# A change to a kernel

A Trainium2 kernel in raw Bass. Each change is traced through the code before it is run; then its result is given, and at the end why.

## The inputs

The reference program's inputs, by name, type and shape:

~~~text
L0_attn_x: float32 [8, 512, 128]
L0_attn_norm_w: float32 [128]
L0_attn_in_proj_w: float32 [772, 128]
L0_attn_conv_w: float32 [256, 1, 4]
L0_attn_conv_b: float32 [256]
L0_attn_A_log: float32 [4]
L0_attn_D: float32 [4]
L0_attn_dt_bias: float32 [4]
L0_attn_out_proj_w: float32 [128, 256]
L0_ffn_Wg: float32 [8, 128]
L0_ffn_W1: float32 [8, 512, 128]
L0_ffn_b1: float32 [8, 512]
L0_ffn_Wo: float32 [128, 256]
L0_ffn_bo: float32 [128]
L1_attn_ln_w: float32 [128]
L1_attn_ln_b: float32 [128]
L1_attn_Wh: float32 [128, 512]
L1_attn_bh: float32 [512]
L1_attn_Wqk: float32 [128, 128]
L1_attn_bqk: float32 [128]
L1_attn_qk_w: float32 [4, 128]
L1_attn_qk_b: float32 [4, 128]
L1_attn_rel_table: float32 [32]
L1_attn_Wout: float32 [256, 128]
L1_attn_bout: float32 [128]
L1_ffn_w_gate: int32 [384, 128]
L1_ffn_w_up: int32 [384, 128]
L1_ffn_w_down: int32 [128, 384]
~~~

## The kernel

This version passes the check below. Parts that the changes do not touch are left out, as marked.

~~~python
import concourse.bass as bass
from concourse import mybir
from contextlib import ExitStack
ALU = mybir.AluOpType
ACT = mybir.ActivationFunctionType
AX = mybir.AxisListType
F32 = mybir.dt.float32
F32R = mybir.dt.float32r
BF16 = mybir.dt.bfloat16
I32 = mybir.dt.int32
U32 = mybir.dt.uint32
P = 128
SEQS, TOK = 8, 512
CH = TOK // P
NT = SEQS * CH
HEADS, HD = 4, 64
INNER = HEADS * HD
EXPERTS, HID = 8, 256
GROUP = 32
# ... lines 20 to 28 left out
def build(nc, x_in, vectors, rows, in_wT, W1T, b1, squares, W4, b4, Wff, out):
    ctx = ExitStack()
    with ctx:
        def sb(name, shape, dt=F32):
            return ctx.enter_context(nc.sbuf_tensor(name, shape, dt))
        def sem(name):
            return ctx.enter_context(nc.semaphore(name))
# ... lines 36 to 40 left out
        def bank(b):
            return ps[:, b, :]
        ident = sb("ident", [P, P])
        identb = sb("identb", [P, P], BF16)
        negavg = sb("negavg", [P, P])
        avgrow = sb("avgrow", [1, P])
        cumneg = sb("cumneg", [P, P])
        allneg = sb("allneg", [P, P])
        far4 = sb("far4", [P, HEADS, P], BF16)
        mhalf = sb("mhalf", [P, 2, CH])
        iota8 = sb("iota8", [P, EXPERTS])
        iota8i = sb("iota8i", [P, EXPERTS], I32)
        near = sb("near", [P, P])
        before = sb("before", [P, P])
# ... lines 55 to 60 stand in the diff
        wg_hi = sb("wg_hi", [P, EXPERTS], F32R)
        wg_lo = sb("wg_lo", [P, EXPERTS], F32R)
        columns = sb("columns", [P, 23])
        normw, convb, dskip, lnw, lnb = (columns[:, a:b] for a, b in ((0, 1), (9, 11), (11, 13), (13, 14), (14, 15)))
        convw = columns[:, 1:9].rearrange("p (h k) -> p h k", h=2)
        qkw, qkb = columns[:, 15:19], columns[:, 19:23]
        shared = sb("shared", [P, 296])
        alog, dtb, table = shared[:, 0:4], shared[:, 4:8], shared[0:GROUP, 8:40]
        bo_rows, bout_rows = shared[:, 40:168], shared[:, 168:296]
        out_weights = sb("out_weights", [P, 6, P])
        w_out, w_o, w_att = (out_weights[:, 2 * k:2 * k + 2] for k in range(3))
# ... lines 72 to 87 left out
        add = sb("add", [P, CH, P])
# ... lines 89 to 104 left out
        def sb(name, shape, dt=F32):
            return early.enter_context(nc.sbuf_tensor(name, shape, dt))
        x_shift = sb("x_shift", [P, SEQS, CH])
        x_rstd = sb("x_rstd", [P, SEQS, CH])
        XT_hi = sb("XT_hi", [P, SEQS, TOK], F32R)
        XT_lo = sb("XT_lo", [P, SEQS, TOK], F32R)
        NC = NT * HEADS
        cpartsT = sb("cpartsT", [P, 3, P], BF16)
        dt_t, ecum_t, etail_t, dec_t = (sb(n, [P, SEQS, CH, HEADS]) for n in ("dt_t", "ecum_t", "etail_t", "dec_t"))
        expA = sb("expA", [P, HEADS])
        parts = sb("parts", [P, NT, P], BF16)
# ... lines 116 to 122 stand in the diff
        Bf = sb("Bf", [P, TOK])
        Cf = [sb(f"Cf{k}", [P, TOK]) for k in range(2)]
        taps = [sb("taps", [P, TOK])[:], add[:].rearrange("p c d -> p (c d)"), Z[:].rearrange("p c d -> p (c d)")]
        St = sb("St", [P, INNER])
        Sd = sb("Sd", [P, INNER])
        tails = sb("tails", [P, 8, P])
        ytok = tails[:, 0:4].rearrange("p (k c) d -> p k (c d)", k=2)
        yf = tails[:, 4:8].rearrange("p (k c) d -> p k c d", k=2)
        sm = tails
        assert NC == P
        dtx = sb("dtx", [P, 2, INNER])
        wdtx = sb("wdtx", [P, INNER])
        cparts = wdtx[:, 0:3 * NC // 2].bitcast(BF16).rearrange("p (q n) -> p q n", q=3)
        Btok = sb("Btok", [P, P])
        Edec = sb("Edec", [P, 2, HEADS, P])
        Mdec = Edec
        early.close()
        def sb(name, shape, dt=F32):
            return ctx.enter_context(nc.sbuf_tensor(name, shape, dt))
        lg = sb("lg", [P, CH, EXPERTS])
# ... lines 143 to 145 left out
        ge = sb("ge", [P, 4, CH, EXPERTS + 1])
        gs = sb("gs", [P, 6, CH])
        pick = sb("pick", [P, 2, CH, EXPERTS])
        comb = [sb(f"comb{k}", [P, CH, EXPERTS]) for k in range(2)]
        csum = [sb(f"csum{k}", [P, CH]) for k in range(2)]
        sig = sb("sig", [P, 4, HID])
        gb = sb("gb", [P, 2, EXPERTS, HID])
# ... lines 153 to 166 left out
        x_loaded, w1_loaded, weights_loaded, rel_written, rel_loaded = (
            sem(n) for n in ("x_loaded", "w1_loaded", "weights_loaded", "rel_written", "rel_loaded"))
        consts, zeroed, fillers = sem("consts"), sem("zeroed"), sem("fillers")
        set_v, set_t, set_a, set_g = sem("set_v"), sem("set_t"), sem("set_a"), sem("set_g")
        rows_moved, out_stored = sem("rows_moved"), sem("out_stored")
        zT_stashed = [sem(f"zT_stashed{k}") for k in range(2)]
        add_made, x_new, stats_made, mv_made, scale_made, z_made = (
            sem(n) for n in ("add_made", "x_new", "stats_made", "mv_made", "scale_made", "z_made"))
        zT_made, hi_made, lo_made = sem("zT_made"), sem("hi_made"), sem("lo_made")
        pool_step = sem("pool_step")
        res_made, rstats_made, rmv_made, rrstd_made = (
            sem(n) for n in ("res_made", "rstats_made", "rmv_made", "rrstd_made"))
        fold_made, folded, w1hi_made, w1lo_made, dt_made = (
            sem(n) for n in ("fold_made", "folded", "w1hi_made", "w1lo_made", "dt_made"))
        step_v, step_a = sem("step_v"), sem("step_a")
        expA_made, cum_in_psum, cum_copied, parts_made, partsT_in_psum, shifted_made, wlo_made, resD_made = (
            sem(n) for n in ("expA_made", "cum_in_psum", "cum_copied", "parts_made", "partsT_in_psum", "shifted_made",
                             "wlo_made", "resD_made"))
        xs_made, ladd_made, x_final = sem("xs_made"), sem("ladd_made"), sem("x_final")
        taps_made, conv2_made = sem("A_taps"), sem("A_conv2")
        early_loaded, waited, resA_made, fill_v = sem("early_loaded"), sem("waited"), sem("resA_made"), sem("fill_v")
        proj_made, tap_made, conv_made, bc_made, th_made, xc_made, tz_made, gz_made = (
            sem("A_" + n) for n in ("proj", "tap", "conv", "bc", "th", "xc", "tz", "gz"))
        G_made, T_made, D_made, E_made, M_made, dtx_made, btok_made, wdtx_made = (
            sem("A_" + n) for n in ("G", "T", "D", "E", "M", "dtx", "btok", "wdtx"))
        Y_made, y1_made, y_made, S_made, sd_made, st_made, YT_made, yf_made, yg_made, out_made, z1_made = (
            sem("A_" + n) for n in ("Y", "y1", "y", "S", "sd", "st", "YT", "yf", "yg", "out", "z1"))
        h_made, sig_made, g_made, half_made, acc_made, accT_in_psum, accT_made, moe_made = (
            sem("B_" + n) for n in ("h", "sig", "g", "half", "acc", "accTp", "accT", "moe"))
        logits_made, gate_v, gate_a = sem("B_logits"), sem("B_gate_v"), sem("B_gate_a")
        cproj_made, cact_made, var_made, s1_made, s2_made, lkT_made, lkt_made, att_made = (
            sem("C_" + n) for n in ("proj", "act", "var", "s1", "s2", "lkT", "lkt", "att"))
        kv_made, kvs_made, o_made, og_made, cout_made, cz_made, czb_made = (
            sem("C_" + n) for n in ("kv", "kvs", "o", "og", "out", "cz", "czb"))
        gu_made, sg_made, hf_made, dn_made = (
            sem("D_" + n) for n in ("gu", "sg", "hf", "dn"))
# ... lines 203 to 209 stand in the diff
        def wait_apart(engine, semaphore, value):
            engine.wait_ge(semaphore, value).then_inc(waited, 1)
        @block.sync
        def _(sp):
            def x_pair(j):
                sp.dma_start(X[:].rearrange("p (j two) c d -> p j (two c) d", two=2)[:, j],
                             x_pairs[j].rearrange("(c p) d -> p c d", p=P)).then_inc(x_loaded, 16)
            def w1_pair(j):
                sp.dma_start(w1.rearrange("p (j two) n -> p j two n", two=2)[:, j], w1_pairs[j].rearrange("e p n -> p e n")).then_inc(w1_loaded, 16)
            def stash(i, par):
                sp.wait_ge(hi_made, i + 1)
                sp.dma_start(XT_hi[:, i, :].bitcast(F32), ZT_hi[par][:].bitcast(F32)).then_inc(zT_stashed[par], 16)
                wait_apart(sp, lo_made, i + 1)
                sp.dma_start(XT_lo[:, i, :].bitcast(F32), ZT_lo[par][:].bitcast(F32)).then_inc(zT_stashed[par], 16)
            x_pairs = x_in.rearrange("(j two) t d -> j (two t) d", two=2)
            w1_pairs = W1T.rearrange("(j two) p n -> j two p n", two=2)
            def next_x(j):
                sp.wait_ge(x_loaded, 16 * j)
                x_pair(j)
            def next_w1(j):
                sp.wait_ge(w1_loaded, 16 * j)
# ... lines 231 to 237 stand in the diff
            next_w1(1)
            next_x(2)
            for dst, src in ((out_weights[:], squares.rearrange("k p n -> p k n")), (w4[:], W4), (b4r[:], b4),
                             (wffn_i, Wff)):
                sp.dma_start(dst, src).then_inc(weights_loaded, 16)
            stash(0, 0)
            next_w1(2)
            stash(1, 1)
            next_x(3)
            next_w1(3)
# ... lines 248 to 252 left out
            sp.dma_start(parts_scratch.rearrange("(p q n) -> p q n", q=3, n=P), cpartsT[:]).then_inc(parts_written, 16)
            sp.wait_ge(parts_written, 16)
            sp.dma_start(parts[0:3 * HEADS, :, :], parts_scratch.rearrange("(t r n) -> r t n", r=3 * HEADS, n=P))\
# ... lines 256 to 270 left out
        def _(pool):
            pool.memset(ident[:], 0.0).then_inc(set_g, 1)
            pool.memset(negavg[:], -1.0 / P).then_inc(set_g, 1)
            pool.memset(avgrow[:], 1.0 / P).then_inc(set_g, 1)
            pool.memset(mhalf[:], -0.5).then_inc(set_g, 1)
            pool.memset(allneg[:], -1.0).then_inc(set_g, 1)
            pool.wait_ge(set_g, 5)
            pool.affine_select(out=ident[:], in_=ident[:], compare_op=ALU.not_equal, fill=1.0, base=0,
                               pattern=[[-1, P]], channel_multiplier=1).then_inc(consts, 1)
            pool.affine_select(out=cumneg[:], in_=allneg[:], compare_op=ALU.is_ge, fill=0.0, base=0,
                               pattern=[[1, P]], channel_multiplier=-1).then_inc(consts, 1)
            pool.iota(iota8i[:], pattern=[[1, EXPERTS]], base=0, channel_multiplier=0).then_inc(consts, 1)
# ... lines 283 to 288 stand in the diff
                k = 2 if twice else 1
                wait_apart(pool, mv_made, (n + 1) * CH)
                wait_apart(pool, scale_made, n)
                if twice:
                    wait_apart(pool, xs_made, 2 * (i if stage == 0 else SEQS + i))
                m, v = mv[:, :, 0], mv[:, :, 1]
                pool.tensor_scalar(negmean[:], m, -1.0, None, ALU.mult).then_inc(pool_step, 1)
                pool.tensor_scalar(vars_t[:, 0], v, LN_EPS, None, ALU.add).then_inc(pool_step, 1)
                if twice:
                    eps2 = RMS_EPS if stage == 0 else LN_EPS
                    pool.tensor_scalar(vars_t[:, 1], v, 1.0 + eps2, LN_EPS * eps2, ALU.mult, ALU.add)\
# ... lines 300 to 314 left out
                    pool.tensor_tensor(x_shift[:, i, :], negmean[:], rstds[:, 0], ALU.mult).then_inc(xs_made, 1)
                return done
            def res_scales(stage, i, done):
                n = (stage - 1) * SEQS + i
                wait_apart(pool, rmv_made, (n + 1) * CH)
                wait_apart(pool, rrstd_made, n)
                pool.tensor_scalar(rnegmean[:], rmv[:, :, 0], -1.0, None, ALU.mult).then_inc(pool_step, 1)
                pool.tensor_scalar(rvar[:], rmv[:, :, 1], LN_EPS, None, ALU.add).then_inc(pool_step, 1)
                wait_apart(pool, pool_step, done + 2)
                pool.tensor_tensor(res_rstd[:, i, :], rvar[:], mhalf[:, 0], ALU.pow).then_inc(pool_step, 1)
                wait_apart(pool, pool_step, done + 3)
# ... lines 326 to 332 stand in the diff
            done = SEQS * STEPS[0]
# ... lines 334 to 350 stand in the diff
            for g in range(P // GROUP):
                pool.memset(before[GROUP * g:GROUP * (g + 1), 0:GROUP * (g + 1)], 0.0).then_inc(fillers, 1)
            pool.wait_ge(fillers, 2 + P // GROUP)
            def decayedA(i, c):
                pool.wait_ge(dtx_made, i * CH + c + 1)
                pool.wait_ge(S_made, i * 3 + c)
                pool.tensor_tensor(wdtx[:].rearrange("p (h d) -> p h d", h=HEADS),
                                   dtx[:, c % 2].rearrange("p (h d) -> p h d", h=HEADS),
                                   etail_t[:, i, c, :].unsqueeze(2).to_broadcast([P, HEADS, HD]), ALU.mult)\
                    .then_inc(wdtx_made, 1)
            def convA(i, k):
# ... lines 362 to 367 left out
            def stepA(i, c, par, done, first=False, last=False):
                if c + 1 < CH - 1:
                    decayedA(i, c + 1)
                    pool.wait_ge(st_made, i * 3 + c + 1)
                    pool.tensor_tensor(Sd[:].rearrange("p (h d) -> p h d", h=HEADS),
                                       St[:].rearrange("p (h d) -> p h d", h=HEADS),
                                       dec_t[:, i, c + 1, :].unsqueeze(2).to_broadcast([P, HEADS, HD]), ALU.mult)\
# ... lines 375 to 388 left out
                return done
            def gateA(t, c, par):
                pool.wait_ge(yf_made, 2 * t + 2)
                pool.tensor_tensor(yf[:, c % 2], yf[:, c % 2], gz[par][:, :, cols(c)], ALU.mult).then_inc(yg_made, 1)
            def stageA(i, par, done, first=False, last=False):
                for c in range(CH):
                    done = stepA(i, c, par, done, first, last)
                return done
            for k in range(1, 4):
                convA(0, k)
# ... lines 399 to 405 stand in the diff
                               pattern=[[1, P]], channel_multiplier=-1).then_inc(fillers, 1)
            with pool.Fori(1, SEQS - 2, 2) as i:
                stageA(i, 1, done + (i - 1) * STEPS_RES)
                stageA(i + 1, 0, done + i * STEPS_RES)
            done += (SEQS - 2) * STEPS_RES
            done = stageA(SEQS - 1, 1, done, last=True)
            gateA(NT - 1, CH - 1, 1)
            done = res_scales(1, SEQS - 1, done)
            def stageB(i, done, nxt, first=False):
                for c in range(CH):
                    t = i * CH + c
                    pool.wait_ge(g_made, t * EXPERTS + 4 + BCREDIT)
# ... lines 418 to 421 left out
                    pool.wait_ge(g_made, t * EXPERTS + 8 + BCREDIT)
# ... lines 423 to 476 left out
        def _(act):
            def hi(stage, i, par, free, value):
# ... lines 479 to 481 left out
                act.activation(ZT_hi[par][:], bank(5), ACT.Copy).then_inc(hi_made, 1)
# ... lines 483 to 493 left out
                if tiles[0] == 0:
                    wait_apart(act, rrstd_made, n + 1)
                    wait_apart(act, x_new, n)
                for c in tiles:
                    act.activation(add[:, c], RES[:, i, c], ACT.Identity, bias=res_shift[:, i, c:c + 1],
                                   scale=res_rstd[:, i, c:c + 1]).then_inc(add_made, 1)
            def input_z(i, c, made):
                act.activation(z1[:, c], X[:, i, c], ACT.Identity, bias=x_shift[:, i, c:c + 1],
                               scale=x_rstd[:, i, c:c + 1]).then_inc(made, 1)
            act.wait_ge(early_loaded, 16 * NEARLY)
# ... lines 504 to 509 stand in the diff
            def stage0(i, par, first=False, last=False):
                if not first:
                    act.wait_ge(dt_made, i - 1)
                hi(0, i, par, None if first else zT_stashed[par], (i - par) * 16)
                if not last:
                    z(0, i + 1)
                w1_part(i)
            z(0, 0)
            for par in range(2):
                stage0(par, par, first=True)
            with act.Fori(2, SEQS - 3, 2) as i:
                stage0(i, 0)
# ... lines 522 to 528 stand in the diff
            def tapA(i, half):
                act.wait_ge(proj_made, i * 6 + half + 1)
                act.wait_ge(xc_made, i * 2)
                act.activation(u[:, half], bank(half), ACT.Identity, bias=convb[:, half:half + 1],
                               scale=convw[:, half, 3:4]).then_inc(tap_made, 1)
                if half == 1:
                    act.wait_ge(conv2_made, i * 3)
                    for k in range(1, 4):
                        act.activation(taps[k - 1], bank(1), ACT.Identity,
                                       scale=convw[:, 1, 3 - k:4 - k]).then_inc(taps_made, 1)
            act.wait_ge(set_v, 3)
# ... lines 540 to 544 left out
            act.activation(small(ecum_t), sm[:, 3], ACT.Exp).then_inc(step_a, 1)
            act.activation(small(etail_t), sm[:, 4], ACT.Exp).then_inc(step_a, 1)
            act.activation(small(dec_t), bank(4)[:, 0:NC], ACT.Exp).then_inc(step_a, 1)
# ... lines 548 to 552 left out
            def bcA(i, n, par):
# ... lines 554 to 559 left out
                act.activation((Bf, Cf[par])[n][:], bank(n), ACT.Copy).then_inc(bc_made, 1)
# ... lines 561 to 565 left out
            def decayA(i, c):
# ... lines 567 to 569 left out
                if c < CH - 1:
                    act.wait_ge(dtx_made, i * CH + c + 1)
                    act.wait_ge(S_made, i * 3 + c)
                    act.activation(Btok[:], bank(3)[:, INNER:INNER + P], ACT.Copy).then_inc(btok_made, 1)
            def stepA(i, c, par, first=False, last=False):
                if c < CH - 1:
                    decayA(i, c + 1)
                if c == 0:
# ... lines 578 to 580 left out
                    act.activation(ytok[:, 0], bank(6)[:, 0:INNER], ACT.Copy).then_inc(y_made, 1)
                    act.wait_ge(S_made, i * 3 + 1)
                    act.activation(St[:], bank(7)[:, 0:INNER], ACT.Copy).then_inc(st_made, 1)
# ... lines 584 to 616 left out
            for n, (h, w) in enumerate(((wff_hi, wff), (w4_hi, w4s), (wg_hi, wg))):
                act.wait_ge(set_v, (7, 9, 10)[n])
                act.activation(h[:], w[:], ACT.Copy).then_inc(set_a, 1)
# ... lines 620 to 628 left out
            def accT_copy(t):
                act.wait_ge(accT_in_psum, t + 1)
                act.wait_ge(moe_made, t)
                act.activation(accT[:], bank(6)[:, 0:HID].rearrange("p (k n) -> p k n", k=2), ACT.Copy)\
                    .then_inc(accT_made, 1)
            def stageB(i, par, nxt, after, first=False, last=False):
                for c in range(CH):
                    t = i * CH + c
                    for e in range(EXPERTS):
                        n = t * EXPERTS + e
# ... lines 639 to 645 left out
                        if (c, e) in ((0, 7), (1, 0), (1, 1), (1, 2)):
                            z(*nxt, ((e + 1) % EXPERTS,))
# ... lines 648 to 676 left out
            def kvC(i, c):
                act.wait_ge(kv_made, i * 3 + c + 1)
                act.wait_ge(o_made, i * 2)
                act.activation(kvs[:, c], bank(3)[:, 0:HID], ACT.Copy, scale=1.0 / GROUP).then_inc(kvs_made, 1)
            def stageC(i, par, nxt, last=False):
# ... lines 682 to 684 left out
                act.activation(lkt[:].rearrange("p c d -> p (c d)"), bank(2), ACT.Copy).then_inc(lkt_made, 1)
# ... lines 686 to 711 left out
            def residD(i):
                wait_apart(act, dn_made, i + 1)
                act.activation(RES[:, i].rearrange("p c d -> p (c d)"), bank(7), ACT.Copy).then_inc(resD_made, 1)
# ... lines 715 to 736 left out
        def _(dve):
# ... lines 738 to 759 left out
            def lo(stage, i, par):
                dve.wait_ge(hi_made, stage * SEQS + i + 1)
                dve.tensor_tensor(ZT_lo[par][:], bank(5), ZT_hi[par][:].bitcast(F32), ALU.subtract).then_inc(lo_made, 1)
# ... lines 763 to 774 left out
                for c in range(CH):
                    dve.bn_stats(rstats_t[:, c], RES[:, i, c]).then_inc(rstats_made, 1)
            def rbn_aggr(stage, i):
                n = (stage - 1) * SEQS + i
                apart(rstats_made, (n + 1) * CH)
                apart(rrstd_made, n)
                for c in range(CH):
                    dve.bn_aggr(rmv[:, c], rstats_t[:, c]).then_inc(rmv_made, 1)
            dve.memset(credit[:, 0:1], 0.0).then_inc(g_made, BCREDIT)
            dve.memset(credit[:, 1:2], 0.0).then_inc(hf_made, DCREDIT)
            dve.wait_ge(x_loaded, 16)
# ... lines 786 to 791 stand in the diff
                dve.tensor_tensor(w1_lo[:, i, :], w1[:, i, :], w1_hi[:, i, :].bitcast(F32), ALU.subtract)\
                   .then_inc(w1lo_made, 1)
            def stage0(i, par, first=False, last=False):
                if not last:
                    if par == 0:
                        dve.wait_ge(x_loaded, (i + 4) * 8)
                    stats(0, i + 2)
                lo(0, i, par)
                if not first:
                    w1lo(i - 1)
                dve.wait_ge(fold_made, i + 1)
# ... lines 803 to 823 left out
                dve.tensor_copy(wffn[:], wffn_i).then_inc(set_v, 1)
            other_weights()
            stage0(SEQS - 2, 0, last=True)
            stage0(SEQS - 1, 1, last=True)
            w1lo(SEQS - 1)
            cb = lambda a: a.unsqueeze(1).to_broadcast([P, NT, HEADS])
            th3 = lambda a: a.rearrange("p (t h) -> p t h", h=HEADS)
            flat = lambda a: a[:].rearrange("p s c h -> p (s c h)")
            steps = [0]
            def step(ins):
                steps[0] += 1
# ... lines 835 to 841 stand in the diff
            step(dve.tensor_tensor(sm[:, 7], sm[:, 2], sm[:, 6], ALU.mult))
            step(dve.tensor_tensor(sm[:, 5], sm[:, 7], sm[:, 7], ALU.mult))
            step(dve.tensor_scalar(sm[:, 6], sm[:, 5], 1.0 / 15, None, ALU.mult))
            for k in (13, 11, 9, 7, 5, 3):
                step(dve.scalar_tensor_tensor(sm[:, 6], sm[:, 6], 1.0 / k, sm[:, 5], ALU.add, ALU.mult))
            step(dve.scalar_tensor_tensor(sm[:, 6], sm[:, 6], 1.0, sm[:, 7], ALU.add, ALU.mult))
            step(dve.tensor_scalar(sm[:, 1], sm[:, 0], 0.0, None, ALU.max))
# ... lines 849 to 855 stand in the diff
                else:
                    dve.wait_ge(conv_made, i * 3 + k - 1)
                dve.scalar_tensor_tensor(u[:, 0, k:], bank(0)[:, 0:TOK - k], convw[:, 0, 3 - k:4 - k],
                                         u[:, 0, k:], ALU.mult, ALU.add).then_inc(conv_made, 1)
            convA(0, 1)
            dve.wait_ge(cum_in_psum, 2)
            dve.tensor_copy(sm[:, 3], bank(3)[:, 0:NC]).then_inc(cum_copied, 1)
            dve.wait_ge(cum_copied, 1)
            dve.tensor_tensor(sm[:, 4], bank(4)[:, 0:NC], sm[:, 3], ALU.subtract).then_inc(cum_copied, 1)
            dve.tensor_copy(cparts[:, 0], sm[:, 3]).then_inc(parts_made, 1)
            dve.wait_ge(parts_made, 1)
            dve.tensor_tensor(sm[:, 5], sm[:, 3], cparts[:, 0], ALU.subtract).then_inc(parts_made, 1)
            dve.wait_ge(parts_made, 2)
            dve.tensor_copy(cparts[:, 1], sm[:, 5]).then_inc(parts_made, 1)
            dve.wait_ge(parts_made, 3)
            dve.tensor_tensor(sm[:, 6], sm[:, 5], cparts[:, 1], ALU.subtract).then_inc(parts_made, 1)
            dve.wait_ge(parts_made, 4)
            dve.tensor_copy(cparts[:, 2], sm[:, 6]).then_inc(parts_made, 1)
# ... lines 874 to 877 left out
            def add_biases():
# ... lines 879 to 881 left out
                dve.tensor_tensor(wg[:], wg[:], bank(6)[:, P:P + EXPERTS], ALU.add).then_inc(set_v, 1)
            def heads(a):
                return a.rearrange("p (h d) -> p h d", h=HEADS)
            def byhead(a, i, c):
                return a[:, i, c, :].unsqueeze(2).to_broadcast([P, HEADS, HD])
# ... lines 887 to 901 left out
            def decayed(i, c):
                dve.wait_ge(E_made, i * CH + c + 1)
                dve.wait_ge(G_made, i + 1)
                dve.tensor_tensor(Mdec[:, c % 2], Edec[:, c % 2],
                                  bank(5)[:, cols(c)].unsqueeze(1).to_broadcast([P, HEADS, P]), ALU.mult)\
# ... lines 907 to 985 left out
            def gateB(i, par, part):
                g = [i * GATE_STEPS + GATE_AT[part]]
                def step(ins):
                    g[0] = g[0] + 1
                    ins.then_inc(gate_v, 1)
                def after():
                    dve.wait_ge(gate_v, g[0])
                def bc(a):
                    return a.to_broadcast([P, CH, EXPERTS])
                below, sg1, sg2, ex = (ge[:, k] for k in range(4))
                total, both, first, sum2 = (gs[:, k] for k in range(4))
                e2 = ex[:, :, EXPERTS]
                if part == 0:
                    dve.wait_ge(logits_made, i + 1)
                    step(dve.tensor_copy(lg[:], bank(4)[:, 0:CH * EXPERTS].rearrange("p (c e) -> p c e", c=CH)))
                elif part == 1:
                    apart(gate_v, g[0])
                    for c in range(CH):
                        step(dve.max(top[:, c], lg[:, c]))
                elif part == 2:
                    after()
                    step(dve.tensor_tensor(below[:, :, 0:EXPERTS], lg[:], bc(top[:, :, 0:1]), ALU.subtract))
                    step(dve.tensor_tensor(below[:, :, EXPERTS:], top[:, :, 1:2], top[:, :, 0:1], ALU.subtract))
                    for c in range(CH):
                        step(dve.max_index(topi[:, c], top[:, c], lg[:, c]))
                elif part == 3:
                    after()
                    step(dve.tensor_copy(topf[:], topi[:, :, 0:2]))
                elif part == 4:
                    after()
                    iota_b = iota8[:].unsqueeze(1).to_broadcast([P, CH, EXPERTS])
                    step(dve.tensor_tensor(pick[:, 0], iota_b, bc(topf[:, :, 0:1]), ALU.is_equal))
                    step(dve.tensor_tensor(pick[:, 1], iota_b, bc(topf[:, :, 1:2]), ALU.is_equal))
                elif part == 5:
                    dve.wait_ge(gate_a, (i + 1) * 2)
                    step(dve.reciprocal(ex, sg2))
                elif part == 6:
                    after()
                    step(dve.tensor_tensor(ex, ex, sg1, ALU.mult))
                elif part == 7:
                    after()
                    step(dve.reduce_sum(total, ex[:, :, 0:EXPERTS], AX.X))
                elif part == 8:
                    after()
                    step(dve.scalar_tensor_tensor(both, total, TOP_EPS, e2, ALU.mult, ALU.add))
                    step(dve.tensor_tensor(pick[:, 1], pick[:, 1], bc(ex[:, :, EXPERTS:]), ALU.mult))
                elif part == 9:
                    after()
                    step(dve.tensor_scalar(both, both, 1.0, None, ALU.add))
                    step(dve.tensor_scalar(sum2, e2, 1.0, None, ALU.add))
                    step(dve.tensor_tensor(pick[:, 0], pick[:, 0], pick[:, 1], ALU.add))
                elif part == 10:
                    after()
                    step(dve.reciprocal(first, both))
                elif part == 11:
                    after()
                    step(dve.tensor_tensor(csum[par][:], sum2, first, ALU.mult))
                    step(dve.tensor_tensor(comb[par][:], pick[:, 0], bc(first.unsqueeze(2)), ALU.mult))
# ... lines 1044 to 1049 left out
            def residB(i, par, tiles, done):
                dve.wait_ge(moe_made, (i + 1) * CH)
                for c in tiles:
                    ins = dve.scalar_tensor_tensor(RES[:, i, c], bo_rows[:], csum[par][:, c:c + 1], bank(7)[:, cols(c)],
# ... lines 1054 to 1057 left out
            def stageB(i, par, first=False, last=False):
                for c in range(CH):
                    t = i * CH + c
                    for e in range(EXPERTS):
                        dve.wait_ge(sig_made, t * EXPERTS + e + 1)
# ... lines 1063 to 1194 left out
        def _(pe):
            def split3(dst, lhs, rhs, start=True, stop=True):
                (lh, ll), (rh, rl) = lhs, rhs
                pe.matmul(dst, lh, rh, start=start, stop=False)
                pe.matmul(dst, lh, rl, start=False, stop=False)
                return pe.matmul(dst, ll, rh, start=False, stop=stop)
# ... lines 1201 to 1206 left out
                for c in range(CH):
                    ins = pe.transpose(bank(5)[:, cols(c)], Z[:, c], ident[:])
                ins.then_inc(zT_made, 1)
            def zt(par, c=None):
                part = slice(0, TOK) if c is None else cols(c)
                return ZT_hi[par][:, part], ZT_lo[par][:, part]
            pe.wait_ge(consts, 5)
            def stage0(i, par):
                zT(0, i, None, None)
                pe.wait_ge(w1_loaded, (i + 2) * 8 if par == 0 else (i + 1) * 8)
# ... lines 1217 to 1228 stand in the diff
            with pe.Fori(2, SEQS - 1, 2) as i:
                stage0(i, 0)
                stage0(i + 1, 1)
            def bias_products():
                pe.wait_ge(set_v, 6)
                for dst, part in ((bank(7), slice(0, 512)), (bank(6)[:, 0:P], slice(512, 640))):
                    pe.matmul(dst, lnb_avg[:], w4[:, part], start=True, stop=False)
                    pe.matmul(dst, avgrow[:], b4r[:, part], start=False, stop=False)
                    pe.matmul(dst, negavg[:], w4s[:, part], start=False, stop=True)
                pe.matmul(bank(6)[:, P:P + EXPERTS], negavg[:], wg[:], start=True, stop=True).then_inc(set_t, 1)
            PROJ = [256, 384, 512, 640, 0, 128]
            def projA(i, k):
# ... lines 1241 to 1245 left out
                split3(bank(k % 2), (w_in_hi[:, col:col + P], w_in_lo[:, col:col + P]),
                       (XT_hi[:, i, :], XT_lo[:, i, :])).then_inc(proj_made, 1)
            def chunk_in(i, c, par):
# ... lines 1249 to 1262 left out
                for h in range(HEADS):
                    ins = pe.matmul(bank(4)[:, cols(h)], headrows[:, h, :], parts[:, t, :], start=False,
                                    stop=h == HEADS - 1)
# ... lines 1266 to 1283 left out
            def stepA(i, c, par, first=False, last=False):
# ... lines 1285 to 1289 left out
                for h in range(HEADS):
# ... lines 1291 to 1312 left out
                        pe.wait_ge(resA_made, t - 2)
                    outA(t - 2, (c + 2) % CH)
                if not (first and c == 0):
                    yT_A(t - 1, (c + 3) % CH)
                if c == CH - 1 and last:
                    zT(1, 0, M_made, NT)
            def stageA(i, par, first=False, last=False):
                for c in range(CH):
                    stepA(i, c, par, first, last)
            pe.wait_ge(folded, SEQS)
            pe.wait_ge(zT_stashed[0], 32)
# ... lines 1324 to 1330 stand in the diff
            pe.wait_ge(lo_made, SEQS)
            for q in range(3):
                ins = pe.transpose(bank(5).bitcast(BF16)[:, q * P:(q + 1) * P], cparts[:, q], identb[:])
            ins.then_inc(partsT_in_psum, 1)
            for k in range(2, 6):
                projA(0, k)
            for k in range(2):
                pe.wait_ge(zT_stashed[k], 16 * SEQS)
            pe.wait_ge(parts_made, 6)
            pairsA(0, 0)
            pe.wait_ge(rows_moved, 16)
# ... lines 1342 to 1353 left out
            def logitsB(i, par):
                pe.wait_ge(lo_made, SEQS + i + 1)
                pe.wait_ge(gate_v, i * GATE_STEPS)
                for c in range(CH):
                    ins = split3(bank(4)[:, c * EXPERTS:(c + 1) * EXPERTS], zt(par, c), (wg_hi[:], wg_lo[:]))
# ... lines 1359 to 1372 left out
            def stageB(i, par, first=False, last=False):
                for c in range(CH):
                    t = i * CH + c
                    for e in range(EXPERTS):
                        pe.wait_ge(g_made, t * EXPERTS + e + 1)
                        split3(bank(e % 4), zt(par, c), (w1_hi[:, e], w1_lo[:, e])).then_inc(h_made, 1)
                        if not (first and c < 2):
                            if e == 1:
                                accT_B(t - 2, c % 2)
                            if e == 6:
                                moe_out(t - 2, i if c >= 2 else i - 1, (c + 2) % 4)
                        if e == 5 and c == 1:
                            zT(*((2, 0) if last else (1, i + 1)), None, None)
# ... lines 1386 to 1392 stand in the diff
            stageB(0, 0, first=True)
            with pe.Fori(1, SEQS - 2, 2) as i:
                stageB(i, 1)
                stageB(i + 1, 0)
            stageB(SEQS - 1, 1, last=True)
            accT_B(NT - 2, 0)
            moe_out(NT - 2, SEQS - 1, CH - 2)
            def w4p(a, b):
                return w4_hi[:, a:b], w4_lo[:, a:b]
            def projC(i, par, n):
                pe.wait_ge(lo_made, 2 * SEQS + i + 1)
                if n == 0:
                    pe.wait_ge(lkt_made, i)
                    ins = split3(bank(2), w4p(512, 640), zt(par))
                elif n in (1, 4):
# ... lines 1408 to 1411 left out
                    for c in range(2):
                        ins = split3(bank(3 + k)[:, c * HID:(c + 1) * HID], zt(par, 2 * k + c), w4p(0, HID))
                else:
                    pe.wait_ge(cact_made, i * 5)
                    ins = split3(bank(n - 2), w4p(HID + P * (n - 2), HID + P * (n - 1)), zt(par))
                ins.then_inc(cproj_made, 1)
            def kvC(i, par, c):
                if c > 0:
                    pe.wait_ge(kvs_made, i * 3 + c)
                pe.matmul(bank(3)[:, 0:HID], lkt[:, c], vt[par][:, c], start=c == 0, stop=True, skip_group_check=True)\
# ... lines 1422 to 1430 left out
            def stageC(i, par, nxt, first=False, last=False):
# ... lines 1432 to 1458 left out
                for half in range(2):
                    for c in range(CH):
                        dst = bank(6 + half)[:, cols(c)]
                        ins = pe.matmul(dst, vt[par][:, c, cols(half)], at[:, 0, cols(c)], start=True, stop=c == 0)
                        if c > 0:
                            ins = pe.matmul(dst, kvs[:, c - 1, cols(half)], q[:, 1, cols(c)], start=False, stop=True)
# ... lines 1465 to 1468 left out
            pe.wait_ge(g_made, NT * EXPERTS + BCREDIT)
# ... lines 1470 to 1489 left out
            def stageD(i, par, first=0, last=0):
                pe.wait_ge(lo_made, 3 * SEQS + i + 1)
                for m in range(3):
                    pe.wait_ge(hf_made, i * 3 + m + 1)
                    for b, col in ((m, m * P), ((3, 4, 6)[m], FFN + m * P)):
                        ins = split3(bank(b), (wff_hi[:, col:col + P], wff_lo[:, col:col + P]), zt(par))
# ... lines 1496 to 1508 left out
_INS = ["x", "vectors", "rows", "in_wT", "W1T", "b1", "squares", "W4", "b4", "Wff"]
def kernel(L0_attn_x, L0_attn_norm_w, L0_attn_in_proj_w, L0_attn_conv_w, L0_attn_conv_b, L0_attn_A_log, L0_attn_D,
# ... lines 1511 to 1525 left out
    arrays = dict(
# ... lines 1527 to 1532 left out
        in_wT=T(L0_attn_in_proj_w), W1T=np.asarray(L0_ffn_W1).transpose(0, 2, 1), b1=row(L0_ffn_b1),
# ... lines 1534 to 1547 left out
~~~

## The check

Each version is built for the chip and then run in the instruction-level simulator with its race detector on. The run must end, and the outputs must be finite and agree with the reference within bounds. A version can fail by a data race, a semaphore race, a deadlock, NaN or inf, wrong values, a read of memory that it has not written, or a refusal by the build. The simulator fills memory that was never written with NaN and refuses most reads of bytes that still belong to an earlier tile. The race detector takes semaphore waits and drains, with what follows from them, as order. Queue order serves between TensorE's matmuls and transposes, except in the row-tile case below; on another engine it does not order a compute instruction's write after an earlier compute instruction's read, whatever the distance. It also counts as data races, when nothing orders them, two engines on one PSUM bank and 32-partition quadrant, reads included; two matmuls from different row tiles of one tiling mode into one bank and quadrant; and two Pool instructions in which different Q7 cores both read or both write the same 16 partitions, the cores being counted from each operand's start partition. A wait on an engine's compute instruction covers its earlier compute instructions. Most reads of SBUF or PSUM bytes last written under another tensor's name are refused, padding included.

## Change 1, to the kernel above

~~~diff
--- before.py
+++ after.py
@@ -55,6 +55,7 @@
         w_in = sb("w_in", [P, 772])
         w_in_hi = sb("w_in_hi", [P, 772], F32R)
         w_in_lo = sb("w_in_lo", [P, 772], F32R)
+        w_dt = sb("w_dt", [P, 2, HEADS], F32R)
         w1 = RES[:].rearrange("p s c d -> p s (c d)")
         w1_hi = sb("w1_hi", [P, EXPERTS, 512], F32R)
         w1_lo = sb("w1_lo", [P, EXPERTS, 512], F32R)
@@ -116,7 +117,8 @@
         headrows = sb("headrows", [P, HEADS, P], BF16)
         headrows_neg = sb("headrows_neg", [P, HEADS, P], BF16)
         work = sb("work", [P, 8, TOK])
-        b1r = work[0:1]
+        b1e, b1_hi, b1_lo = work[0:EXPERTS, 0], work[0:EXPERTS, 1].bitcast(F32R), work[0:EXPERTS, 2].bitcast(F32R)
+        pick_row = work[0:EXPERTS, 3:5].rearrange("p a n -> p (a n)").rearrange("p (e n) -> p e n", e=EXPERTS)
         u = work[:, 0:2]
         xc = [work[:, 2:4], work[:, 4:6]]
         gz = [work[:, 6:8], sb("gz1", [P, 2, TOK])[:]]
@@ -203,7 +205,7 @@
         block = ctx.enter_context(nc.Block())
         def cols(c):
             return slice(c * P, (c + 1) * P)
-        parts_written = sem("parts_written")
+        parts_written, b1_made = sem("parts_written"), sem("b1_made")
         NEARLY, NLOADS = 4, 4
         BCREDIT = 4
         DCREDIT = 3
@@ -231,7 +233,7 @@
                 w1_pair(j)
             x_pair(0)
             for dst, src in ((columns[:], vectors), (w_in[:], in_wT), (shared[:], rows.to_broadcast([P, 296])),
-                             (b1r.rearrange("p e n -> p (e n)"), b1)):
+                             (b1e, b1.rearrange("o (e n) -> (o e) n", e=EXPERTS))):
                 sp.dma_start(dst, src).then_inc(early_loaded, 16)
             w1_pair(0)
             next_x(1)
@@ -283,6 +285,10 @@
             pool.wait_ge(consts, 3)
             pool.tensor_copy(iota8[:], iota8i[:]).then_inc(consts, 1)
             pool.tensor_copy(identb[:], ident[:]).then_inc(consts, 1)
+            pool.memset(pick_row, 1.0 / P).then_inc(set_g, 1)
+            pool.wait_ge(set_g, 6)
+            pool.affine_select(out=pick_row, in_=pick_row, compare_op=ALU.is_equal, fill=0.0, base=0,
+                               pattern=[[-1, EXPERTS], [0, P]], channel_multiplier=1).then_inc(b1_made, 1)
             def scales(stage, i, done):
                 n = stage * SEQS + i
                 twice = stage in (0, 2)
@@ -326,7 +332,8 @@
                 pool.tensor_tensor(res_shift[:, i, :], rnegmean[:], res_rstd[:, i, :], ALU.mult).then_inc(rrstd_made, 1)
                 return done + STEPS_RES
             done = scales(0, 0, 0)
-            pool.wait_ge(set_a, 1)
+            pool.wait_ge(set_a, 2)
+            pool.tensor_tensor(w_dt[:, 1], w_in[:, 768:772], w_dt[:, 0].bitcast(F32), ALU.subtract).then_inc(wlo_made, 1)
             pool.tensor_tensor(w_in_lo[:], w_in[:], w_in_hi[:].bitcast(F32), ALU.subtract).then_inc(wlo_made, 1)
             with pool.Fori(1, SEQS) as i:
                 scales(0, i, i * STEPS[0])
@@ -334,17 +341,17 @@
             pool.memset(parts[:].bitcast(F32), 0.0).then_inc(set_g, 1)
             pool.memset(headrows[:], 1.0).then_inc(set_g, 1)
             pool.memset(far4[:], 0.0).then_inc(set_g, 1)
-            pool.wait_ge(set_g, 8)
+            pool.wait_ge(set_g, 9)
             pool.affine_select(out=headrows[:], in_=headrows[:], compare_op=ALU.is_ge, fill=0.0, base=0,
                                pattern=[[-3, HEADS], [0, P]], channel_multiplier=1).then_inc(set_g, 1)
             pool.affine_select(out=far4[:], in_=far4[:], compare_op=ALU.is_ge, fill=FAR, base=0,
                                pattern=[[0, HEADS], [1, P]], channel_multiplier=-1).then_inc(set_g, 1)
-            pool.wait_ge(set_g, 10)
+            pool.wait_ge(set_g, 11)
             pool.affine_select(out=headrows[:], in_=headrows[:], compare_op=ALU.is_ge, fill=0.0, base=2,
                                pattern=[[3, HEADS], [0, P]], channel_multiplier=-1).then_inc(set_g, 1)
-            pool.wait_ge(set_g, 11)
+            pool.wait_ge(set_g, 12)
             pool.tensor_scalar(headrows_neg[:], headrows[:], -1.0, None, ALU.mult).then_inc(set_g, 1)
-            pool.wait_ge(set_g, 12)
+            pool.wait_ge(set_g, 13)
             pool.memset(near[:], FAR).then_inc(fillers, 1)
             pool.memset(before[:], 1.0 / GROUP).then_inc(fillers, 1)
             pool.wait_ge(fillers, 2)
@@ -399,7 +406,7 @@
             decayedA(0, 0)
             done = stageA(0, 0, done, first=True)
             for n, (lo, w, hi) in enumerate(((wff_lo, wff, wff_hi), (w4_lo, w4s, w4_hi), (wg_lo, wg, wg_hi))):
-                pool.wait_ge(set_a, n + 2)
+                pool.wait_ge(set_a, n + 3)
                 pool.tensor_tensor(lo[:], w[:], hi[:].bitcast(F32), ALU.subtract).then_inc(wlo_made, 1)
             pool.wait_ge(rel_loaded, 16 * (P // GROUP))
             pool.affine_select(out=near[:], in_=near[:], compare_op=ALU.is_ge, fill=FAR, base=0,
@@ -504,6 +511,8 @@
             act.activation(expA[:], alog[:], ACT.Exp).then_inc(expA_made, 1)
             act.wait_ge(set_v, 1)
             act.activation(w_in_hi[:], w_in[:], ACT.Copy).then_inc(set_a, 1)
+            act.activation(w_dt[:, 0], w_in[:, 768:772], ACT.Copy).then_inc(set_a, 1)
+            act.activation(b1_hi, b1e, ACT.Copy).then_inc(b1_made, 1)
             def w1_part(i):
                 wait_apart(act, folded, i + 1)
                 act.activation(w1_hi[:, i, :], w1[:, i, :], ACT.Copy).then_inc(w1hi_made, 1)
@@ -522,7 +531,7 @@
                 stage0(i + 1, 1)
             stage0(SEQS - 2, 0)
             stage0(SEQS - 1, 1, last=True)
-            act.wait_ge(step_v, 1)
+            act.wait_ge(step_v, 2)
             act.activation(sm[:, 1], sm[:, 0], ACT.Abs).then_inc(step_a, 1)
             act.wait_ge(step_a, 1)
             act.activation(sm[:, 2], sm[:, 1], ACT.Exp, scale=-1.0).then_inc(step_a, 1)
@@ -786,6 +795,8 @@
             stats(0, 0)
             dve.wait_ge(early_loaded, 16 * NEARLY)
             dve.tensor_scalar(w_in[:], w_in[:], normw[:], None, ALU.mult).then_inc(set_v, 1)
+            dve.wait_ge(b1_made, 2)
+            dve.tensor_tensor(b1_lo, b1e, b1_hi.bitcast(F32), ALU.subtract).then_inc(b1_made, 1)
             stats(0, 1)
             def w1lo(i):
                 dve.wait_ge(w1hi_made, i + 1)
@@ -835,7 +846,9 @@
                 ins.then_inc(step_v, 1)
                 dve.wait_ge(step_v, steps[0])
             dve.wait_ge(dt_made, SEQS)
-            step(dve.tensor_tensor(th3(sm[:, 0]), th3(bank(2)[:, 0:NC]), cb(dtb[:]), ALU.add))
+            dt_raw = bank(2)[:, 0:2 * NC].rearrange("p (t k h) -> p t k h", k=2, h=HEADS)
+            step(dve.tensor_tensor(th3(sm[:, 0]), dt_raw[:, :, 0], cb(dtb[:]), ALU.add))
+            step(dve.tensor_tensor(th3(sm[:, 0]), th3(sm[:, 0]), dt_raw[:, :, 1], ALU.add))
             dve.wait_ge(step_a, 2)
             step(dve.tensor_scalar(sm[:, 5], sm[:, 2], 2.0, None, ALU.add))
             step(dve.reciprocal(sm[:, 6], sm[:, 5]))
@@ -849,7 +862,7 @@
             step(dve.scalar_tensor_tensor(flat(dt_t), sm[:, 6], 2.0, sm[:, 1], ALU.mult, ALU.add))
             dve.wait_ge(expA_made, 1)
             step(dve.tensor_tensor(th3(sm[:, 7]), th3(flat(dt_t)), cb(expA[:]), ALU.mult))
-            assert steps[0] == 16
+            assert steps[0] == 17
             def convA(i, k):
                 if k == 1:
                     dve.wait_ge(tap_made, i * 2 + 1)
@@ -1217,12 +1230,18 @@
                 pe.wait_ge(early_loaded, 16 * NEARLY)
                 pe.wait_ge(folded, max(i - 1, 0) if isinstance(i, int) else i - 1)
                 pe.matmul(bank(par), negavg[:], w1[:, i, :], start=True, stop=False)
-                pe.matmul(bank(par), avgrow[:], b1r[:, i, :], start=False, stop=True).then_inc(fold_made, 1)
+                pe.wait_ge(b1_made, 3)
+                pe.matmul(bank(par), pick_row.bitcast(F32R)[:, i, :], b1_hi, start=False, stop=False)
+                pe.matmul(bank(par), pick_row.bitcast(F32R)[:, i, :], b1_lo, start=False, stop=True)\
+                  .then_inc(fold_made, 1)
                 pe.wait_ge(lo_made, i + 1)
-                pe.wait_ge(wlo_made, 1)
-                for c in range(CH):
-                    ins = split3(bank(2)[:, 0:NC].rearrange("p (s c h) -> p s c h", s=SEQS, c=CH)[:, i, c, :], zt(par, c),
-                                 (w_in_hi[:, 768:772], w_in_lo[:, 768:772]))
+                pe.wait_ge(wlo_made, 2)
+                for c in range(CH):
+                    dst = bank(2)[:, 0:2 * NC].rearrange("p (s c r) -> p s c r", s=SEQS, c=CH)[:, i, c]
+                    zh, zl = zt(par, c)
+                    pe.matmul(dst[:, 0:2 * HEADS], zh, w_dt[:].rearrange("p k h -> p (k h)"), start=True, stop=False,
+                              skip_group_check=True)
+                    ins = pe.matmul(dst[:, 0:HEADS], zl, w_dt[:, 0], start=False, stop=True, skip_group_check=True)
                 ins.then_inc(dt_made, 1)
             for par in range(2):
                 stage0(par, par)
@@ -1324,7 +1343,7 @@
             projA(0, 0)
             projA(0, 1)
             bias_products()
-            pe.wait_ge(step_v, 16)
+            pe.wait_ge(step_v, 17)
             pe.matmul(bank(3)[:, 0:NC], cumneg[:], sm[:, 7], start=True, stop=True).then_inc(cum_in_psum, 1)
             pe.matmul(bank(4)[:, 0:NC], allneg[:], sm[:, 7], start=True, stop=True).then_inc(cum_in_psum, 1)
             pe.wait_ge(parts_made, 5)
@@ -1386,7 +1405,7 @@
                         if e == 2 and c == 2 and not last:
                             logitsB(i + 1, 1 - par)
             pe.wait_ge(w1lo_made, SEQS)
-            pe.wait_ge(wlo_made, 4)
+            pe.wait_ge(wlo_made, 5)
             logitsB(0, 0)
             pe.wait_ge(resA_made, NT - 1)
             outA(NT - 1, CH - 1)
~~~

### Trace

1. Hunks in order.
- `w_dt`, [P, 2, 4] F32R, is a new buffer of 32 bytes per partition.
- `b1r` goes. Partitions 0:8 of `work` now hold `b1e` (slot 0), `b1_hi` (1), `b1_lo` (2) and `pick_row` (3:5, viewed [8, 8, 128]).
- Semaphore `b1_made` is added.
- The `b1` DMA now fills [8, 512].
- Pool gains a memset and an affine_select on `pick_row`, and a subtract into `w_dt[:, 1]`. Its `set_g`, `set_a` and `wlo_made` counts move by one.
- ACT gains copies to `w_dt[:, 0]` and `b1_hi`, and its `step_v` wait becomes 2.
- DVE gains `b1_lo` and a second dt addition, so `steps` becomes 17.
- PE replaces one bias matmul by two. It replaces the dt `split3` by two matmuls on 256 columns of bank 2. It waits for 17 and 5.

2. Does the `b1` view have the right shape? `b1` comes from `row(...)`, and `"o (e n) -> (o e) n"` with e=8 splits its 4096 elements into [8, 512]. `work[0:EXPERTS, 0]` is [8, 512]. The DMA keeps its +16 on `early_loaded`, so `16 * NEARLY` = 64 still counts four transfers.

3. Is `pick_row` a correct selector? The affine value is p - e, with step 0 over the last 128. Where it is zero, 1/128 stays; elsewhere 0.0 is filled. For expert i, `pick_row[:, i, :]` is [8, 128], with 1/128 in row i only. Then lhsT.T @ `b1_hi` gives b1_hi[i, n]/128 on all 128 output rows. The old `avgrow` product gave b1[i, n]/128. The `b1_lo` matmul adds the remainder. i=0, i=4 and i=7 each pick their own row.

4. Is `pick_row` ordered on Pool? Five memsets bring `set_g` to 5 and the new one makes 6; `pool.wait_ge(set_g, 6)` stands before the affine_select. Both operands start at partition 0 and use eight partitions, so the same core serves both.

5. The later `set_g` counts are: parts, headrows and far4 make 9; two selects 11; the next select 12; `headrows_neg` 13. The waits 9, 11, 12, 13 match. How SP and PE learn that `parts` and `headrows` are ready is partly in left-out lines (248 to 252 and 1342 to 1353 among them), so any such count there cannot be checked. The printed waits on `set_g` are all Pool's.

6. Can different increments meet a wait on `b1_made`? The contributors are Pool's select (+1), ACT's `b1_hi` (+1) and DVE's `b1_lo` (+1). DVE issues its own only after `dve.wait_ge(b1_made, 2)`, so value 2 needs both of the others. PE's 3 needs all. Neither wait can be met by a subset.

7. Could those waits form a cycle? Pool's select needs only its own constants. ACT's `b1_hi` follows `act.wait_ge(set_v, 1)`, and DVE raises `set_v` just before waiting for `b1_made`. ACT's earlier wait is `early_loaded`, raised by SP. DVE then goes on to `stats(0, 1)`. PE stands at 3 after `zT(0, 0, ...)`, which needs `stats(0, 0)`, already issued, and Pool's `scales(0, 0, 0)`, which comes before Pool's wait for `set_a` 2. In the loop the wait for 3 is simply already true.

8. `w_dt`: ACT writes half 0 after `set_v` 1 and makes `set_a` 2. Pool waits for 2, then writes half 1 as `wlo_made` 1 and `w_in_lo` as 2. PE waits for 2, which covers both halves and `w_in_lo`. The later ACT weights make `set_a` 3, 4, 5, and Pool waits `n + 3`. The lo parts raise `wlo_made` to 3, 4, 5, and PE waits for 5. All agree.

9. Does the dt layout add up? Row r = k*4 + h. With `w_dt` flattened (k h), the first matmul writes zh·hi in columns 0:4 and zh·lo in 4:8. The second adds zl·hi into 0:4. Summing both halves gives the same three products as `split3`.

The PSUM page of the Trainium skill says that a `first_mm` clears bits of the whole bank, not data. Chunk c's start therefore clears the bits of finished chunks, which nothing accumulates into again. Columns 0:4 get their bits set by the first matmul, so the second adds. Columns 4:8 are written once. At i=7, c=3 the block is columns 248:256, inside the 512-column bank.

10. DVE's reads: `dt_raw` is [P, 32, 2, 4], and `dt_raw[:, :, 0]` is [P, 32, 4], matching `th3(sm[:, 0])` at 128 columns. Each addition has one PSUM input, the other being `dtb` or `sm` in SBUF, so the limit of one PSUM tensor input holds. `step` waits after the first, which orders the in-place second. ACT's Abs waits for 2, so it sees the full sum. The assertion count: the old sequence was 16, plus one is 17. PE waits for 17 before `cumneg`.

11. Is bank 2 touched while DVE reads it? DVE waits for `dt_made` 8, after PE's last dt matmul. Until its wait for 17, PE's printed work is banks 0 and 1 for `projA`, then banks 7 and 6 in `bias_products`. The second read closes before 17.

12. Who overwrites the new bytes in `work`? `u` covers slots 0:2 and `xc[0]` 2:4. ACT writes `u` after `proj_made`, which PE raises behind all of stage0; PE matmuls complete in program order, so reads of `b1_hi`, `b1_lo` and `pick_row` are over. `xc[0]` and `xc[1]` are formed from u's convolution, after that again. The bytes stay under the name `work`.

13. Are operands legal? `b1_hi` and `b1_lo` are written through F32R views. `pick_row` is written as F32 by Pool and read by PE through `bitcast(F32R)`. Would the builder object to an operand not produced as F32R? `XT_hi` also reaches PE as F32R after a write seen as F32, but by DMA, so it is not the same case. The Trainium skill does not state a rule on this. The values 0 and 1/128 lose nothing under any rounding. The register index i now sits on the stationary operand's free offset, and no printed line refuses that. The DVE subtract has both SBUF inputs at partition 0, one quadrant.

14. Space grows by 32 bytes per partition. The total cannot be formed from the printed lines.

15. Weighing: every printed count, index and order agrees. The riskiest new access is PE's read of the bias operands produced by three engines, closed by `pe.wait_ge(b1_made, 3)`. What remains is the F32-to-F32R view of `pick_row` at the build, and any `set_g` count in unseen lines; neither is shown to fail. The forecast is a pass.

Verdict before the run: it passes the check (chance of passing: 69 in 100).

### Result

The version was refused by the build.

~~~text
AssertionError: a register-held lhsT / LDWEIGHTS address is not supported with float32r operands
  line 1565, in kernel: build(nc, *args, out)
  line 1207, in build: @block.tensor
  line 1249, in _: stage0(i, 0)
  line 1234, in stage0: pe.matmul(bank(par), pick_row.bitcast(F32R)[:, i, :], b1_hi, start=False, stop=False)
~~~

## Trying a fix

The build refuses a float32r matmul whose stationary address sits in a register. Line 1249 calls `stage0(i, 0)` inside `pe.Fori(2, SEQS - 1, 2)`, so `i` is a register there, and line 1234 passes `pick_row.bitcast(F32R)[:, i, :]` as lhsT. The change set this off: before it the stationary operand was the fixed `avgrow[:]` and only the moving `b1r[:, i, :]` followed `i`. The `b1_lo` matmul repeats the slip. The dt matmuls take fixed `zt(par, c)`. The calls for `par` 0 and 1 passed because their index is a Python integer. One repair is to give both selectors a constant address. Unrolling this one loop in Python does so for both and keeps the eight-row bias and its split; a diagonal moving operand would fill `work` for each half.

~~~diff
--- before.py
+++ after.py
@@ -1246,5 +1246,5 @@
             for par in range(2):
                 stage0(par, par)
-            with pe.Fori(2, SEQS - 1, 2) as i:
+            for i in range(2, SEQS - 1, 2):
                 stage0(i, 0)
                 stage0(i + 1, 1)
~~~

The range gives 2, 4 and 6, so `stage0` runs for 2 to 7 with constant addresses. Every wait keeps its value: `folded` still takes i - 1, and `w1_loaded` takes the same formulas. The other engines keep their loops, since only semaphores join them. The static calls already built with the float32r view. A longer TensorE program and a hidden fault in left-out counts or in the bias and dt values remain as risks; a pass is likelier. Chance of passing: 77 in 100.

The patched version was refused by the build.

~~~text
DOES NOT COMPILE: [INTERNAL_ERROR] [NCC_INLA001] Unhandled exception with message: === BIR verification failed ===
Reason: Instruction output is consumed by FP32r matmult I-6775 but is not rounded to FP32r
Instruction: I-56
Opcode: DMACopy
Instruction Source: (DMACopy: I-56)Source Kernel "kernel:"File "kernel.py",line 237
Output index: 0
Argument AP:
Access Pattern: [[4096,8],[1,512]]
Offset: 0
Memory Location: {work}@SB<0,186368>(128x16384)#Internal DebugInfo: <work||[128, 8, 512]>
~~~

### A second try, on top of the first

The register address is gone, and a fault that it hid now shows: the compiler wants what FP32r matmult I-6775 consumes rounded to FP32r. It names the writer I-56, the `b1e` DMA, with pattern [[4096,8],[1,512]] at offset 0 of `work`. The matmuls read other slots, so the test likely goes by whole tensor. The change put `b1_hi`, `b1_lo` and `pick_row` into F32 `work` as float32r views; `pick_row` is also written as F32 by Pool. One repair is to give all three operands F32R tensors with rounded writers. The message puts `work` at 186368, and the buffers printed after it end 512 bytes below 224 KiB, so 8192 more bytes do not fit beside them. A short scope lets `gz1`, `Bf` and `Cf0` reuse them.

~~~diff
--- before.py
+++ after.py
@@ -118,5 +118,8 @@
         headrows_neg = sb("headrows_neg", [P, HEADS, P], BF16)
         work = sb("work", [P, 8, TOK])
-        b1e, b1_hi, b1_lo = work[0:EXPERTS, 0], work[0:EXPERTS, 1].bitcast(F32R), work[0:EXPERTS, 2].bitcast(F32R)
+        with ExitStack() as brief:
+            b1_hi, b1_lo, b1_pick = (brief.enter_context(nc.sbuf_tensor(n, shape, F32R))[:] for n, shape in (
+                ("b1_hi", [EXPERTS, 512]), ("b1_lo", [EXPERTS, 512]), ("b1_pick", [EXPERTS, EXPERTS, P])))
+        b1e = work[0:EXPERTS, 0]
         pick_row = work[0:EXPERTS, 3:5].rearrange("p a n -> p (a n)").rearrange("p (e n) -> p e n", e=EXPERTS)
         u = work[:, 0:2]
@@ -513,4 +516,6 @@
             act.activation(w_in_hi[:], w_in[:], ACT.Copy).then_inc(set_a, 1)
             act.activation(w_dt[:, 0], w_in[:, 768:772], ACT.Copy).then_inc(set_a, 1)
+            act.wait_ge(b1_made, 1)
+            act.activation(b1_pick, pick_row, ACT.Copy).then_inc(b1_made, 1)
             act.activation(b1_hi, b1e, ACT.Copy).then_inc(b1_made, 1)
             def w1_part(i):
@@ -796,5 +801,5 @@
             dve.wait_ge(early_loaded, 16 * NEARLY)
             dve.tensor_scalar(w_in[:], w_in[:], normw[:], None, ALU.mult).then_inc(set_v, 1)
-            dve.wait_ge(b1_made, 2)
+            dve.wait_ge(b1_made, 3)
             dve.tensor_tensor(b1_lo, b1e, b1_hi.bitcast(F32), ALU.subtract).then_inc(b1_made, 1)
             stats(0, 1)
@@ -1231,7 +1236,7 @@
                 pe.wait_ge(folded, max(i - 1, 0) if isinstance(i, int) else i - 1)
                 pe.matmul(bank(par), negavg[:], w1[:, i, :], start=True, stop=False)
-                pe.wait_ge(b1_made, 3)
-                pe.matmul(bank(par), pick_row.bitcast(F32R)[:, i, :], b1_hi, start=False, stop=False)
-                pe.matmul(bank(par), pick_row.bitcast(F32R)[:, i, :], b1_lo, start=False, stop=True)\
+                pe.wait_ge(b1_made, 4)
+                pe.matmul(bank(par), b1_pick[:, i, :], b1_hi, start=False, stop=False)
+                pe.matmul(bank(par), b1_pick[:, i, :], b1_lo, start=False, stop=True)\
                   .then_inc(fold_made, 1)
                 pe.wait_ge(lo_made, i + 1)
~~~

Every operand of the bias matmuls now has its own F32R tensor, written only through F32R outputs. `b1_made` counts Pool 1, ACT 2 and 3, DVE 4, and each wait needs exactly the increments before it, with no cycle. The shared 8192 bytes are written as `Bf`, `Cf0` and `gz1` only in stage A, behind `proj_made` and so behind PE's reads. Risks are a left-out early writer there, the mixed F32 and F32R group, and unseen counts. Chance of passing: 74 in 100.

The patched version passed the check.

The run confirms that both refusals are gone and that the values, races and waits pass the check; the patched version was not run on a chip. The patch cures the fault for the check. It gives up the TensorE loop, now unrolled for `i` 2 to 7, and adds one ACT copy. No run tested the separate tensors with the loop kept, or each operand's move alone. The forecast's "behind `proj_made`" rests partly on left-out lines. The first try's "The static calls already built with the float32r view" held only for the step that traces the kernel: the compiler had not yet seen those calls, and it refused the view in the next run.

## Why change 1 failed

The first rule comes from the message: a float32r matmul may not take its lhsT from a register-held address. Before the change the matmuls of `stage0` used the register only on moving operands and on the output, and lhsT was `negavg[:]`, `avgrow[:]` or the fixed `zt(par, c)`.

The second fault was hidden behind the first. By its message, the compiler requires that an instruction whose output a float32r matmul consumes rounds it to float32r; in this kernel it accepts the DMA into `XT_hi`, a copy of values already rounded. It named the write of `b1e`, although the bias matmuls take `b1_hi`, `b1_lo` and `pick_row` from other slots of `work`. A bitcast of an F32 buffer's slice therefore did not satisfy it. Before the change the bias matmul was plain float32, with `avgrow` and `b1r`, so the F32 writes into `work` met no such rule there. In the patched version `b1_hi`, `b1_lo` and `b1_pick` are F32R tensors, written through F32R outputs, while `b1e` and `pick_row` stay in `work` and no matmul reads them.

On a chip. The build refuses this version, so no program exists and nothing reaches a chip.

The trace in hindsight. Step 13 failed. It reached the right operand, "The register index i now sits on the stationary operand's free offset", and closed it with "no printed line refuses that". That takes the absence of a printed rule for permission. The code showed the novelty: in the printed `Fori` calls of `stage0` the old i stood only on the moving operand and the output, with lhsT fixed.

Step 3 tried only i=0, 4 and 7 as numbers, although the last two are register values in a loop. Step 15 left the register address out.

The same step 13 asked whether an operand not produced as float32r would be refused, and step 15 kept that as a risk. The second run bore the worry out, though its message names the DMA into `b1e` and not `pick_row`. Neither step asked what else is written into `work`; step 13 passed `b1_hi` and `b1_lo` because their own writes go through F32R views.

The other printed counts hold on recount. The patched version raises the last wait on `b1_made` to 4, for the added copy.

To carry over. When a change puts a `Fori` index on a matmul's lhsT, check the operands' dtype: this builder refuses a register-held lhsT address with float32r operands. Trace `stage0` with i as a register as well as with the Python integers of the first calls. Give float32r operands F32R tensors of their own, with rounding writers (in this kernel the compiler also accepts the DMA into `XT_hi`), and do not take them as bitcast slices of a buffer that plain F32 writes share.
